# A change to a kernel

A Trainium2 kernel in Tile. Each change is traced through the code before it is run; then its result is given, and at the end why.

## The inputs

From the reference program:

~~~python
kernel_name = 'mk_macaron_d2_jaxref_r8_38b5b1'
~~~

The reference program's inputs, by name, type and shape:

~~~text
L0_attn_x: float32 [8, 256, 128]
L0_attn_w_q: float32 [128, 128]
L0_attn_w_k: float32 [128, 128]
L0_attn_w_v: float32 [128, 128]
L0_attn_w_o: float32 [128, 128]
L0_ffn_W_in: float32 [128, 128]
L0_ffn_in_norm_w: float32 [128]
L0_ffn_Wr: float32 [8, 128]
L0_ffn_expert_bias: float32 [8]
L0_ffn_Wg: float32 [8, 512, 128]
L0_ffn_Wu: float32 [8, 512, 128]
L0_ffn_Wd: float32 [8, 128, 512]
L0_ffn_enorm_w: float32 [8, 128]
L0_ffn_out_norm_w: float32 [128]
L0_ffn_W_out: float32 [128, 128]
L1_attn_W_uv: float32 [128, 256]
L1_attn_W_o: float32 [128, 128]
L1_attn_rpe_in_w: float32 [1, 32]
L1_attn_rpe_hid_w: float32 [3, 32, 32]
L1_attn_rpe_ln_g: float32 [3, 32]
L1_attn_rpe_ln_b: float32 [3, 32]
L1_attn_rpe_out_w: float32 [32, 128]
L1_attn_decay_gamma: float32 [128]
L1_ffn_W_r: float32 [128, 128]
L1_ffn_W_k: float32 [128, 128]
L1_ffn_W_v: float32 [128, 128]
L1_ffn_mu_r: float32 [128]
L1_ffn_mu_k: float32 [128]
~~~

## The kernel

This version passes the check below. Parts that the changes do not touch are left out, as marked.

~~~python
from contextlib import ExitStack
from functools import partial
import concourse.bass as bass
import concourse.tile as tile
from concourse import mybir
from concourse.bass import ts
from concourse.masks import make_identity
from concourse._compat import with_exitstack
F32 = mybir.dt.float32
AF = mybir.ActivationFunctionType
ALU = mybir.AluOpType
AX = mybir.AxisListType
PSUM = bass.MemoryType.PSUM
P = 128
B, S, D = 8, 256, 128
NCH = 4
TPC = 4
CT = TPC * P
H, HD = 16, 8
E, DFF = 8, 512
NFC = DFF // P
FEAT, LAYERS = 32, 3
RMS_EPS = 1.1920928955078125e-07
LN_EPS = 1e-05
GAMMA_LOW = 0.99
BIG = 1e30
I32 = mybir.dt.int32
NTOK = B * S
ROW = D + 1
# ... lines 30 to 37 stand in the diff
EARLY = (0, 4), (4, 4), (8, 4), (12, 4)
LATE = (0, 4), (4, 4), (8, 4), (12, 2), (14, 2)
WALL = 3 * DFF + D
NEXT = (
    "01021030210201301201023003120021021"
    "21110203301231200230013112030301131"
    "12203211210230320131222233313133203"
# ... lines 45 to 47 left out
TABLE = 2 * E + E * E + NSING * E + 2 * NT * E + NT + 3 * E
@with_exitstack
def macaron_kernel(ctx: ExitStack, tc: tile.TileContext, a: dict, out: bass.AP):
    nc = tc.nc
    const = ctx.enter_context(tc.tile_pool(name="const", bufs=1))
    resid = ctx.enter_context(tc.tile_pool(name="resid", bufs=1))
    norm = ctx.enter_context(tc.tile_pool(name="norm", bufs=2))
    small = ctx.enter_context(tc.tile_pool(name="small", bufs=4))
    xntp = ctx.enter_context(tc.tile_pool(name="xntp", bufs=4))
    banks = ctx.enter_context(ExitStack())
    psum = banks.enter_context(tc.tile_pool(name="psum", bufs=1, space=PSUM))
    turn = {"bank": 0, "pair": 0, "side": ("sa",)}
    def bank(name, tag=None):
        if tag is None or tag == "side":
            tags = ("sa", "sb", "px", "py", "pz") if tag is None else turn["side"]
            tag = tags[turn["bank"] % len(tags)]
            turn["bank"] += 1
        if tag[0] == "p":
            return bank_pair(name, tag)[:, 0, :]
        return psum.tile([P, 512], F32, tag=tag, name=name)
    def bank_pair(name, tag=None):
        if tag is None:
            tag = ("px", "py", "pz")[turn["pair"] % 3]
            turn["pair"] += 1
        return psum.tile([P, 2, 512], F32, tag=tag, name=name)
    ident = const.tile([P, P], F32, tag="ident", name="ident")
    make_identity(nc, ident)
    ln_eps = const.tile([P, 1], F32, tag="ln_eps", name="ln_eps")
    nc.gpsimd.memset(ln_eps, LN_EPS)
    mhalf = const.tile([P, 1], F32, tag="mhalf", name="mhalf")
# ... lines 78 to 83 stand in the diff
    def load_x(c):
        nc.sync.dma_start(xs[c], x_src[:, ts(c, TPC), :])
    def pack(name, widths, rows=P):
        t = const.tile([rows, sum(widths)], F32, tag=name, name=name)
        nc.sync.dma_start(t, a[name])
        cuts, o = [], 0
# ... lines 90 to 94 left out
    win, wr_t, inw, eb, tri, slot, base, order, owner, zrow, tokid = pack(
# ... lines 96 to 98 left out
    tokid = tokid.rearrange("p (t k) -> p t k", k=2).bitcast(I32)
    for c in range(1, NCH):
        load_x(c)
    ones = const.tile([P, P], F32, tag="ones", name="ones")
    nc.vector.memset(ones, 1.0)
    warm = const.tile([P, 1], F32, tag="warm", name="warm")
# ... lines 105 to 107 left out
    hss = [tc.dram_tile([HS_ROWS, ROW], F32, name=f"hs{f}") for f in range(2)]
# ... lines 109 to 128 left out
    def bc_last(ap, n):
        return ap.unsqueeze(len(ap.shape)).to_broadcast([*ap.shape, n])
# ... lines 131 to 135 left out
        nc.scalar.activation(dst, dst, AF.Sqrt, bias=eps, scale=1.0 / D)
        nc.vector.reciprocal(dst, dst)
    def both(*pieces):
        def run():
            for piece in pieces:
                piece()
        return run
    def keep_warm(out, n):
        for o in range(0, n, 4):
            m = min(4, n - o) * P
            nc.tensor.matmul(out[:, 0:m], ident, dft[:, 0, 0:m], start=True, stop=True)
    tf = const.tile([P, 4, D], F32, tag="tf", name="tf")
    filt = const.tile([P, 2, D], F32, tag="filt", name="filt")
    rpe = ctx.enter_context(tc.tile_pool(name="rpe", bufs=2))
    def filter_pieces():
        st = {}
# ... lines 152 to 157 left out
            bs = rpe.tile([P, 2, 6], F32, tag="st", name=f"rpe_st{l}")
# ... lines 159 to 167 left out
        def scaled(l):
# ... lines 169 to 174 left out
            row = [P, 2, FEAT]
# ... lines 176 to 178 left out
        def turned(name):
            src = st["hn"]
            pt = bank(f"prpe_{name}", "sa")[0:FEAT, 0:S]
            for i in range(2):
                nc.tensor.transpose(pt[:, ts(i, P)], src[:, i, :], ident)
            st["ht"] = rpe.tile([FEAT, S], F32, tag="ht", name=f"rpe_ht_{name}")
            nc.vector.tensor_copy(st["ht"], pt)
        def hidden(l):
            ph = bank(f"prh{l}", "sa")[:, 0 : 2 * FEAT].rearrange("p (i f) -> p i f", i=2)
            for i in range(2):
                nc.tensor.matmul(ph[:, i, :], st["ht"][:, ts(i, P)], rpe_hid[:, l, :], start=True, stop=True)
# ... lines 190 to 192 left out
        def last():
            pp = bank("prt", "sa")[:, 0 : 2 * D].rearrange("p (i d) -> p i d", i=2)
            for i in range(2):
                nc.tensor.matmul(pp[:, i, :], st["ht"][:, ts(i, P)], rpe_out, start=True, stop=True)
            nc.vector.tensor_copy(filt, pp)
        pieces = [first]
        for l in range(LAYERS):
            pieces += [
# ... lines 201 to 203 left out
                partial(hidden, l),
            ]
        return pieces + [partial(turned, "out"), last]
    def decay_pieces():
        st = {}
        def base_():
# ... lines 210 to 217 stand in the diff
                nc.scalar.activation(dec[:, i, :], st["lg"], AF.Exp, scale=idx_col[:, i : i + 1])
            nc.vector.tensor_mul(filt, filt, dec)
        def transform():
            pf = bank("ptf", "sb").rearrange("p (q d) -> p q d", q=4)
            for q in range(4):
                for i in range(2):
                    nc.tensor.matmul(
                        pf[:, q, :], dft[:, i, ts(q, P)], filt[:, i, :], start=(i == 0), stop=(i == 1)
                    )
            nc.vector.tensor_copy(tf, pf)
        return [base_, power, transform]
    win_r = const.tile([P, D + E], F32, tag="win_r", name="win_r")
    wmean = const.tile([P, 1], F32, tag="wmean", name="wmean")
    def fold_in():
        nc.vector.tensor_reduce(wmean, win, AX.X, ALU.add)
        nc.vector.tensor_scalar(wmean, wmean, 1.0 / D, None, ALU.mult)
        nc.vector.tensor_scalar(win, win, wmean, None, ALU.subtract)
        wrn = const.tile([P, E], F32, tag="wrn", name="wrn")
        nc.vector.tensor_scalar(wrn, wr_t, inw, None, ALU.mult)
        warm_i = bank("warm_i", "sb")
        for i in range(9):
            nc.tensor.matmul(warm_i[:, ts(i % 4, P)], ident, ident, start=True, stop=True)
        pwr = bank("pwr", "sa")[:, 0 : D + E]
# ... lines 241 to 243 left out
    wout_o = const.tile([P, D], F32, tag="wout_o", name="wout_o")
# ... lines 245 to 253 left out
    thr, upto, nth, tof, eof, tid, vals = cuts((2, E), (E, E), (NSING, E), (NT, E), (NT, E), (NT,), (3, E))
    hrows = [const.tile([P, TPC, 2, ROW], F32, tag=f"hrow{c}", name=f"hrow{c}") for c in range(NCH)]
    lsel = const.tile([P, NCH * TPC, 2], F32, tag="lsel", name="lsel")
    ahead = const.tile([P, NCH * TPC + 1, E], F32, tag="ahead", name="ahead")
    nc.vector.memset(ahead[:, 0, :], 0.0)
    def dispatch(f, i, parts, mp):
        t0, nt = parts[i]
        n = f"f{f}_{i}"
        st = {}
# ... lines 263 to 266 left out
        def turned():
            pt = bank(f"pxt_{n}", "sa")
# ... lines 269 to 305 left out
        def summed():
            ri = small.tile([P, nt], F32, tag="ri", name=f"ri_{n}")
            nc.vector.scalar_tensor_tensor(ri, st["ss"], 1.0 / D, st["z"], ALU.mult, ALU.add)
            if f == 0:
                nc.vector.tensor_copy(hrow[:, :, :, D].bitcast(I32), tokid[:, slots])
            if f == 0 or i >= len(parts) - 2:
                nc.scalar.activation(ri, ri, AF.Sqrt)
            else:
                power_of(ri, ri, mhalf.to_broadcast([P, nt]))
            st["ri"] = ri
# ... lines 316 to 318 left out
        def logits():
            st["lg"] = small.tile([P, nt, E], F32, tag="lg", name=f"lg_{n}")
            nc.vector.tensor_mul(st["lg"], st["u"][:, :, D : D + E], bc_last(st["ri"], E))
# ... lines 322 to 325 left out
        def choice(k):
            sh = [P, nt, E]
# ... lines 328 to 344 left out
        def ranked():
            sh, sh2 = [P, nt, E], [P, nt, 2, E]
# ... lines 347 to 351 left out
            nc.tensor.matmul(pr, ones, ahead[:, slots, :], start=False, stop=True)
            both = small.tile(sh2, F32, tag="both", name=f"both_{n}")
            nc.vector.tensor_mul(both, st["lg"].unsqueeze(2).to_broadcast(sh2), one)
            nc.vector.tensor_reduce(lsel[:, slots, :], both, AX.X, ALU.add)
            st["pr"], st["both"] = pr, both
        def placed():
            sh, sh2 = [P, nt, E], [P, nt, 2, E]
            one, pr, both = st["one"], st["pr"], st["both"]
            at = small.tile(sh, F32, tag="at_row", name=f"at_row_{n}")
            nc.vector.tensor_add(at, pr, base.unsqueeze(1).to_broadcast(sh))
            nc.vector.tensor_mul(both, at.unsqueeze(2).to_broadcast(sh2), one)
            pos = small.tile([P, nt, 2], F32, tag="pos", name=f"pos_{n}")
            nc.vector.tensor_reduce(pos, both, AX.X, ALU.add)
            st["posi"] = small.tile([P, nt, 2], I32, tag="posi", name=f"posi_{n}")
# ... lines 366 to 369 left out
        def rows(ts_=range(nt)):
            for t in ts_:
                if paced:
                    nc.vector.tensor_copy(st["posi"][:, t, :], st["pos"][:, t, :])
                for k in range(2):
                    ins = nc.gpsimd.indirect_dma_start(
                        out=hss[f],
                        out_offset=bass.IndirectOffsetOnAxis(ap=st["posi"][:, t, k : k + 1], axis=0),
                        in_=hrow[:, t, k, :],
                        in_offset=None,
# ... lines 380 to 385 stand in the diff
            start, places = both(summed, inverted, logits, scaled), both(ranked, placed)
            if i == 0:
                return both(turned, measured), *halves, lambda: None, start, *choices, places, rows
            return turned, *halves, measured, start, *choices, places, rows
        if i < len(parts) - 2:
            return turned, *halves, measured, summed, logits, scaled, *choices, both(ranked, placed), rows
        return turned, halves[0], measured, summed, inverted, logits, scaled, *choices, ranked, placed, rows
    def counts(f):
        pc = bank(f"pcnt_{f}", "sb")[:, 0:E]
        nc.tensor.matmul(pc, ones, ahead[:, NCH * TPC, :], start=True, stop=True)
        return pc
    def zeros(pc, mp):
        at = mp.tile([P, E], F32, tag="zat", name="zat", bufs=1)
        nc.vector.tensor_mul(at, pc, owner)
        row = mp.tile([P, 1], F32, tag="zsum", name="zsum", bufs=1)
        nc.vector.tensor_reduce(row, at, AX.X, ALU.add)
        word = mp.tile([P, 1], I32, tag="zword", name="zword", bufs=1)
        nc.vector.scalar_tensor_tensor(word, row, float(ROW), zrow, ALU.mult, ALU.add)
        ins = nc.gpsimd.indirect_dma_start(
            out=hss[0].rearrange("n w -> (n w)").unsqueeze(1),
            out_offset=bass.IndirectOffsetOnAxis(ap=word, axis=0),
            in_=blank[0],
            in_offset=None,
# ... lines 409 to 481 stand in the diff
        nc.sync.dma_start(dst, zeros_)
    def weigh_up(f, mp):
        g = mp.tile([P, NCH * TPC, 2], F32, tag="gates", name=f"gates_{f}", bufs=1)
        mx = mp.tile([P, NCH * TPC], F32, tag="gmx", name=f"gmx_{f}", bufs=1)
        nc.vector.tensor_reduce(mx, lsel, AX.X, ALU.max)
        nc.vector.tensor_sub(g, lsel, bc_last(mx, 2))
        nc.scalar.activation(g, g, AF.Exp)
        nc.vector.tensor_reduce(mx, g, AX.X, ALU.add)
# ... lines 490 to 510 stand in the diff
        def turn_rows(t):
            n, m = f"f{f}_{t}", blocks(t)
            pt = bank(f"pht_{n}", "sa")[:, 0 : m * P]
# ... lines 514 to 520 stand in the diff
            ph = (ph if m == 2 else ph[:, 0:1]).rearrange("p i (k t) -> p (i k) t", t=m * P)
            for k in range(NFC):
                nc.tensor.matmul(
                    ph[:, k, :], w[t][:, o + k * P : o + k * P + P], ht[t], start=True, stop=True
                )
            return ph
        def gate(t):
            pg = hidden(t, "pg", 0)
            sg = mp.tile([P, NFC, TT], F32, tag="sg", name=f"sg_f{f}_{t}", bufs=1)
            sg = sg[:, :, 0 : blocks(t) * P]
            nc.scalar.activation(sg, pg, AF.Silu)
            return sg
        def up(t, sg):
            pu = hidden(t, "pu", DFF)
            hg[t] = mp.tile([P, NFC, TT], F32, tag="hg", name=f"hg_f{f}_{t}", bufs=2)
            hg[t] = hg[t][:, :, 0 : blocks(t) * P]
            nc.vector.tensor_mul(hg[t], pu, sg)
        def down(t):
            n, m = f"f{f}_{t}", blocks(t)
            py = bank(f"py_{n}", "sb")[:, 0 : m * D].rearrange("p (s d) -> p s d", s=m)
            for s in range(m):
                for k in range(NFC):
                    nc.tensor.matmul(
                        py[:, s, :],
                        hg[t][:, k, ts(s, P)],
                        w[t][:, 2 * DFF + k * D : 2 * DFF + k * D + D],
# ... lines 547 to 564 stand in the diff
                    out_offset=bass.IndirectOffsetOnAxis(ap=idx[:, s : s + 1], axis=0),
                    in_=yrow[:, s, :],
                    in_offset=None,
                    bounds_check=2 * NTOK - 1,
                    oob_is_err=False,
# ... lines 570 to 575 stand in the diff
                for fetch in (fetch_rows, fetch_weights) if f else (fetch_weights, fetch_rows):
                    fetch(t)
            turn_rows(turns[0])
            for i, t in enumerate(turns):
                sg = gate(t)
                if i + 1 < n:
                    turn_rows(turns[i + 1])
                up(t, sg)
                if i < len(pieces):
                    pieces[i]()
                if i > 0:
                    down(turns[i - 1])
                if i + 3 < n:
# ... lines 589 to 598 stand in the diff
        here, own = slice(t0, t0 + nt), range(nt)
        st = {} if st is None else st
        def work_(tag, name):
            tag = {"A": "acc", "B": "at", "C": "sq"}[tag]
            return norm.tile([P, TPC, D], F32, tag=tag, name=f"{name}_{n}")
        work = work or work_
        half = half or (lambda tag, name: bank(f"{name}_{n}", "side"))
        my = {}
        def fetch():
            if "y" not in st:
                st["y"] = mp.tile([P, 2, TPC, ROW], F32, tag="y", name=f"y_{n}", bufs=4 if f else 2)
            for k in range(2):
                r = k * NTOK + c * CT + t0 * P
                src = y2[r : r + nt * P, :].rearrange("(t p) c -> p t c", p=P)
                nc.sync.dma_start(st["y"][:, k, here], src)
        def sums():
            my["cf"] = small.tile([P, 2, nt], F32, tag="cf", name=f"cf_{n}")
            y = st["y"][:, :, here, D]
            nc.vector.tensor_scalar(my["cf"], y, 1.0 / D, RMS_EPS, ALU.mult, ALU.add)
            power_of(my["cf"], my["cf"], mhalf.unsqueeze(2).to_broadcast([P, 2, nt]))
        def added():
            y, cf = st["y"][:, :, here], my["cf"]
            at = slice(c * TPC + t0, c * TPC + t0 + nt)
            nc.vector.tensor_mul(cf, cf, gates[:, at, :].rearrange("p t k -> p k t"))
            acc = work("A", "acc")
            for t in own:
                nc.scalar.activation(acc[:, t], y[:, 0, t, 0:D], AF.Copy, scale=cf[:, 0, t : t + 1])
            for t in own:
# ... lines 627 to 630 left out
        def turned():
            acc = my["acc"]
            pt = half("a", "pan")
            for t in own:
                nc.tensor.transpose(pt[:, ts(t, P)], acc[:, t, :], ident)
            my["at"] = work("B", "at").rearrange("p t d -> p (t d)")
            nc.scalar.copy(my["at"][:, 0 : nt * P], pt[:, 0 : nt * P])
            my["ss"] = small.tile([P, nt], F32, tag="ss", name=f"oss_{n}")
            sq = work("C", "osq")
            for t in own:
                nc.scalar.activation(sq[:, t], acc[:, t], AF.Square, accum_out=my["ss"][:, t : t + 1])
        def produced():
            ri = small.tile([P, nt], F32, tag="ri", name=f"ori_{n}")
            nc.vector.tensor_scalar(ri, my["ss"], 1.0 / D, RMS_EPS, ALU.mult, ALU.add)
            power_of(ri, ri, mhalf.to_broadcast([P, nt]))
            pp = half("b", "pout").rearrange("p (t d) -> p t d", t=TPC)
            for t in own:
                nc.tensor.matmul(pp[:, t, :], my["at"][:, ts(t, P)], wout_o, start=True, stop=True)
            my["ri"], my["pp"] = ri, pp
        def update():
            x = xs[c][:, here]
            for t in own:
                nc.vector.scalar_tensor_tensor(
                    x[:, t], my["pp"][:, t], my["ri"][:, t : t + 1], x[:, t], ALU.mult, ALU.add
                )
        return fetch, sums, added, turned, produced, update
    def stagger(chunks, lag):
        n = len(chunks[0])
        for s in range(lag * (len(chunks) - 1) + n):
# ... lines 660 to 673 stand in the diff
        blank.append(qks[0].rearrange("p i g s -> p (i g s)")[:, 0 : 16 * ROW])
        nc.vector.memset(blank[0], 0.0)
        vs = [hp.tile([P, TPC, H, 32], F32, tag=f"v{i}", name=f"v{i}") for i in range(2)]
        ms = [hp.tile([P, 2, H, 32], F32, tag=f"m{i}", name=f"m{i}") for i in range(2)]
        def constant_pieces():
            def lanes(t):
                tc.keep_in_program_order(nc.gpsimd.memset(t, 0.0))
                for gp in range(2):
                    col = (HD + 1) * gp + HD
                    ones_col = t[:, :, ts(gp, H // 2), col : col + 1]
                    tc.keep_in_program_order(nc.gpsimd.memset(ones_col, 1.0))
            def clear(t):
                tc.keep_in_program_order(nc.gpsimd.memset(t, 0.0))
            def ones_row(t):
                row = onehot.unsqueeze(2).to_broadcast([P, 4, CT])
                tc.keep_in_program_order(nc.gpsimd.tensor_copy(t, row))
            return (
                [partial(lanes, t) for t in vs]
# ... lines 692 to 694 left out
        def attention(mixing, leaving, filter_ends):
            scale = HD**-0.5
            with tc.tile_pool(name="at2", bufs=2, reuse_waits="tile") as a2:
                lns, normed, flat, qkc, osbs, ccs, cts, ess, tops = ({} for _ in range(9))
                def norm_sums(c, tiles=(0, TPC)):
                    t0, nt = tiles
                    st = small.tile([P, nt, 6], F32, tag="ast", name=f"ast_{c}_{t0}")
# ... lines 702 to 710 left out
                def norm_rows(c, tiles=(0, TPC)):
                    t0, nt = tiles
# ... lines 713 to 724 left out
                def turn_rows(c, tiles=(0, TPC)):
                    t0, nt = tiles
                    pt = bank(f"pxn_a_{c}_{t0}", "side")
# ... lines 728 to 732 left out
                def to_heads(c, tiles=(0, TPC), part=None):
                    t0, nt = tiles
                    m = nt * P
                    if part != 1:
                        qkc[c, t0] = a2.tile([P, 2, CT], F32, tag="qkc", name=f"qkc_{c}_{t0}")[:, :, 0:m]
# ... lines 738 to 761 left out
                def values(c, tiles=(0, TPC)):
                    t0, nt = tiles
# ... lines 764 to 770 left out
                def turn_back(b):
                    pt = bank(f"pot_{b}", "sa")
# ... lines 773 to 775 left out
                    pt = pt.rearrange("p (n e) -> p n e", e=32)
                    pt = pt[:, :, 0 : 2 * (HD + 1)].rearrange("p n (k d) -> p n k d", k=2)
# ... lines 778 to 781 left out
                def turn_heads(b):
                    pc = bank(f"pcc_{b}", "sa")[:, 0:S]
                    for i in range(2):
                        rows = ccs[b][:, ts(i, H // 2)].rearrange("p n k d -> p (n k d)")
# ... lines 786 to 812 left out
                def weights(s, jp):
                    b, g, c, col = place(s)
                    sc = bank_pair(f"ps_{s}_{jp}", "pz").rearrange("p j (i k) -> p j i k", i=2)
                    def product(i, jj):
                        r = lane(jj, jp)
                        nc.tensor.matmul(
                            sc[:, jj, i, :],
                            ks[c][r, g, col + i * P : col + (i + 1) * P],
                            tops[s][r, :],
                            start=True,
                            stop=True,
                        )
                    return sc, product
# ... lines 826 to 835 left out
                def turn_top(s):
                    b, g, c, col = place(s)
                    pt = bank_pair(f"pmt_{s}", "py")[:, 0, 0:S]
# ... lines 839 to 955 left out
                room = {}
# ... lines 957 to 994 left out
                for s in range(last + 3):
                    turn["side"] = ("sa", "pz") if s <= 1 else ("sa",)
                    new, old, older = s < last, 1 <= s <= last, 2 <= s <= last + 1
                    two = []
                    if older:
                        two.append(weights(s - 2, 1))
                    if new:
                        two.append(scores(s, 0))
                    side_by_side(*two)
                    if older:
                        power(s - 2, 1, two[0][0])
                    if old:
                        turn_top(s - 1)
                    for step in places_[s, "a"]:
                        step()
                    turn["side"] = ("sa", "pz") if s == 0 else ("sa",)
                    if new:
                        top(s, 0, two[-1][0])
                    two = []
                    if old:
                        two.append(weights(s - 1, 0))
                    if new:
                        two.append(scores(s, 1))
                    side_by_side(*two)
                    if old:
                        power(s - 1, 0, two[0][0])
                    if new:
                        top(s, 1, two[-1][0])
                    if older:
# ... lines 1024 to 1030 stand in the diff
            tc.tile_pool(name="banks", bufs=1, space=PSUM, reuse_waits="tile") as bp,
        ):
            def work(c, tag, name, shape=(P, TPC, D)):
                return wp.tile(list(shape), F32, tag=f"{tag}{c}", name=f"{name}_{c}")
            def half(c, tag, name):
                return bp.tile([P, 512], F32, tag=f"b{tag}{c}", name=f"{name}_{c}")
            def tokens(ap):
                return ap.rearrange("p (t d) -> p t d", t=TPC)
            def normed(c, n):
                st = {}
                def sums():
# ... lines 1042 to 1049 left out
                    nc.vector.tensor_scalar(rs, mv[:, :, 1], LN_EPS, None, ALU.add)
                    power_of(rs, rs, mhalf.to_broadcast([P, TPC]))
                    st["mv"], st["rs"] = mv, rs
                def rows():
                    off = small.tile([P, TPC], F32, tag="off", name=f"off_{n}_{c}")
                    nc.vector.scalar_tensor_tensor(
                        off, st["mv"][:, :, 0], -1.0, st["rs"], ALU.mult, ALU.mult
                    )
                    st["xn"] = work(c, "A", f"xn_{n}")
                    for t in range(TPC):
                        nc.scalar.activation(
# ... lines 1061 to 1063 left out
                            bias=off[:, t : t + 1],
                            scale=st["rs"][:, t : t + 1],
# ... lines 1066 to 1069 left out
                        nc.tensor.transpose(st["pt"][:, ts(t, P)], st["xn"][:, t, :], ident)
# ... lines 1071 to 1074 left out
            def channel_mix(c, n):
                st, steps = normed(c, n)
                def mixed():
                    pt = st["pt"].rearrange("p (b s) -> p b s", b=2)
# ... lines 1079 to 1107 left out
            def gated_conv(c):
                st, steps = normed(c, "g")
# ... lines 1110 to 1122 left out
                def gates():
# ... lines 1124 to 1139 left out
                def parts(part):
# ... lines 1141 to 1185 left out
            rest = [combine(1, c, gates, y2, wp, partial(work, c), partial(half, c)) for c in range(NCH)]
            for c in range(NCH):
                rest[c][0]()
            left = [
# ... lines 1190 to 1192 left out
            warm = half(NCH - 1, "b", "warm")
            keep_warm(warm, 42)
            for i, c in enumerate(map(int, NEXT)):
                next(left[c])()
                keep_warm(warm, WARM.get(i, 0))
            for c in range(NCH):
                store(c)
    def combined(f, gates, y2, gp):
        shared = {}
        units = [combine(f, 0, gates, y2, gp, tiles=(t, 2), st=shared) for t in (0, 2)]
        units += [combine(f, c, gates, y2, gp) for c in range(1, NCH)]
        for fetch, *_ in units[:3]:
            fetch()
        lists = [list(rest) for _, *rest in units]
        for after, ahead in ((1, 3), (2, 4)):
            lists[after][1] = both(lists[after][1], units[ahead][0])
        return lists
    EN = mybir.EngineType
    y2s = [tc.dram_tile([2 * NTOK, ROW], F32, name=f"y2{f}") for f in range(2)]
# ... lines 1212 to 1235 stand in the diff
    import numpy as np
    t = np.arange(S)[:, None]
    angle = np.pi * ((2 * np.arange(S)[None, :] + 1) * t % 1024) / 512.0
    dft = np.concatenate([np.cos(angle), -np.sin(angle)], axis=1)
    p = np.arange(P)[:, None]
    e = np.arange(E)
    tok = np.arange(NCH * TPC)[None, :, None] * P + p[:, :, None]
    tokid = np.concatenate([tok, tok + NTOK], axis=2).astype(np.int32).reshape(P, -1)
    i = np.arange(NSING)
    half = i % 2
    pair = np.concatenate([np.arange(NPAIR), NPAIR + i // 2])
    table = np.concatenate(
        [
            TT * e + P,
            TT * e,
# ... lines 1251 to 1253 left out
            np.tile(e, NT),
            TT * pair + P * np.concatenate([np.zeros(NPAIR), half]),
# ... lines 1256 to 1260 left out
    onehot = np.zeros((P, 1))
    onehot[HD::32] = 1.0
    return {
        "tri": p < p.T,
        "slot": np.concatenate([p, p + P], axis=1),
        "base": np.tile(REGION * e + 1, (P, 1)),
# ... lines 1267 to 1277 left out
def kernel(**inputs):
# ... lines 1279 to 1284 left out
    def heads(w):
        return w.reshape(4, 4, HD, D).transpose(3, 1, 0, 2).reshape(D, D)
    def rows(v):
# ... lines 1288 to 1359 left out
~~~

## The check

Each version is built for the chip and then run in the instruction-level simulator with its race detector on. The run must end, and the outputs must be finite and agree with the reference within bounds. A version can fail by a data race, a semaphore race, a deadlock, NaN or inf, wrong values, a read of memory that it has not written, or a refusal by the build. The simulator fills memory that was never written with NaN and refuses most reads of bytes that still belong to an earlier tile. Tile gives a tile its slot at its first write; tiles of one tag take their slots in the order in which the code first writes them, while other ready work may be reordered; a deadlock over slots is found when the kernel is built.

## Change 1, to the kernel above

~~~diff
--- before.py
+++ after.py
@@ -30,8 +30,13 @@
 TT = 256
 NPAIR, NSING = 15, 9
 NT = NPAIR + NSING
-TURNS = [0, 1, 2, 15, 3, 4, 5, 16, 6, 7, 8, 17, 9, 10, 18, 11, 12, 19, 13, 14, 20]
-MORE = [21, 22, 23]
+LEAD = 6
+LEADING = list(range(NT, NT + E))
+TURNS = (
+    [0, 1, 2, 15, 3, 4, 5, 16, 6, 7, 8, 17, 9, 10, 18, 11],
+    [0, 1, 2, 15, 3, 4, 5, 16, 6, 7, 8, 17, 9, 10, 18, 11, 12, 19, 13, 14, 20],
+)
+MORE = [12, 13, 14, 19, 20, 21, 22, 23], [21, 22, 23]
 REGION = NTOK + TT
 HS_ROWS = E * REGION + 1
 FAR = 1 << 20
@@ -78,6 +83,8 @@
     nc.gpsimd.memset(mhalf, -0.5)
     rms_eps = const.tile([P, 1], F32, tag="rms_eps", name="rms_eps")
     nc.gpsimd.memset(rms_eps, RMS_EPS)
+    half_low = const.tile([P, 1], F32, tag="half_low", name="half_low")
+    nc.gpsimd.memset(half_low, GAMMA_LOW + 0.5 * (1.0 - GAMMA_LOW))
     x_src = a["x"].rearrange("b (i p) c -> p (b i) c", p=P)
     out_dst = out.rearrange("b (i p) c -> p (b i) c", p=P)
     xs = [resid.tile([P, TPC, D], F32, tag=f"x{c}", name=f"x{c}") for c in range(NCH)]
@@ -210,8 +217,7 @@
             st["lg"] = rpe.tile([P, D], F32, tag="lg", name="lg")
             nc.scalar.activation(st["lg"], decay, AF.Tanh, scale=0.5)
             half = 0.5 * (1.0 - GAMMA_LOW)
-            nc.vector.tensor_scalar(st["lg"], st["lg"], half, GAMMA_LOW + half, ALU.mult, ALU.add)
-            nc.scalar.activation(st["lg"], st["lg"], AF.Ln)
+            nc.scalar.activation(st["lg"], st["lg"], AF.Ln, scale=half, bias=half_low)
         def power():
             dec = rpe.tile([P, 2, D], F32, tag="dec", name="dec")
             for i in range(2):
@@ -380,6 +386,8 @@
                     )
                     tc.declare_no_dep(ins.ins, group=f"hs{f}", reason="rows of their own")
                     tc.add_to_no_dep_group(f"hs{f}", ins.ins)
+                    if f == 0 and t0 + t >= LEAD:
+                        tc.declare_no_dep(ins.ins, group="lead", reason="full blocks, or not used")
                     tc.keep_in_program_order(ins)
         halves, choices = ([partial(p, i) for i in range(2)] for p in (product, choice))
         if f == 0:
@@ -409,73 +417,131 @@
         )
         tc.declare_no_dep(ins.ins, group="hs0", reason="rows of their own")
         tc.add_to_no_dep_group("hs0", ins.ins)
+        tc.declare_no_dep(ins.ins, group="lead", reason="full blocks, or not used")
         tc.keep_in_program_order(ins)
-    def table(f, pc, mp):
+    def leading(gp, mp, rows, yrows):
+        lead = {"w": {}, "hst": {}, "yrow": {}}
+        flags = gp.tile([P, 2, E], F32, tag="lflags", name="lflags", bufs=1)
+        masks = gp.tile([P, 3, E], I32, tag="lmasks", name="lmasks", bufs=1)
+        idx = gp.tile([P, E], I32, tag="lidx", name="lidx", bufs=1)
+        lead["taken"], lead["base"], lead["masks"], lead["idx"] = flags[:, 0], flags[:, 1], masks, idx
+        def weights(e):
+            lead["w"][NT + e] = mp.tile([P, WALL], F32, tag="w", name=f"w_lead_{e}", bufs=4)
+            nc.sync.dma_start(lead["w"][NT + e], a["wall"][e, :, :])
+        def flagged():
+            pc = bank("plead", "sb")[:, 0:E]
+            nc.tensor.matmul(pc, ones, ahead[:, LEAD, :], start=True, stop=True)
+            full = float(P)
+            nc.vector.scalar_tensor_tensor(masks[:, 2], pc, full, base, ALU.is_ge, ALU.mult)
+            nc.vector.tensor_scalar(flags[:, 0], pc, full, full, ALU.is_ge, ALU.mult)
+            nc.vector.tensor_scalar(masks[:, 0], pc, full, float(FAR - 1), ALU.is_ge, ALU.mult)
+            nc.vector.tensor_scalar(masks[:, 1], pc, full, float(FAR), ALU.is_lt, ALU.mult)
+            nc.vector.tensor_add(flags[:, 1], flags[:, 0], base)
+        def read():
+            for e in range(E):
+                row = nc.values_load(
+                    masks[0:1, 2, e : e + 1], engines=[mybir.EngineType.SP], min_val=0, max_val=HS_ROWS - TT
+                )
+                hst = rows[:, e * ROW : e * ROW + ROW].unsqueeze(1)
+                ins = nc.sync.dma_start(
+                    hst, hss[0][bass.ds(row, P), :].rearrange("(s p) c -> p s c", p=P)
+                )
+                tc.add_to_no_dep_group("lead", ins.ins)
+                lead["hst"][NT + e] = hst
+                lead["yrow"][NT + e] = yrows[:, e * ROW : e * ROW + ROW].unsqueeze(1)
+        return lead, weights, flagged, read
+    def table(f, pc, mp, lead=None, scratch=None):
         def t_(shape, name, dt=F32):
             return mp.tile(shape, dt, tag=f"tab_{name}", name=f"tab_{name}_{f}", bufs=1)
         cnt = t_([P, E], "cnt")
-        nc.vector.tensor_copy(cnt, pc)
-        sh2 = [P, 2, E, E]
-        over = t_(sh2, "over")
-        for k in range(2):
-            nc.vector.tensor_tensor(
-                over[:, k], bc_last(cnt, E), thr[:, k : k + 1, :].to_broadcast([P, E, E]), ALU.is_gt
-            )
+        over = t_([P, 2, E, E], "over")
         num = t_([P, 2, E], "num")
-        nc.vector.tensor_reduce(num, over, AX.X, ALU.add)
-        nc.vector.tensor_sub(num[:, 1], num[:, 1], num[:, 0])
-        for k in range(2):
-            nc.vector.tensor_mul(over[:, k], num[:, k : k + 1, :].to_broadcast([P, E, E]), upto)
         cum = t_([P, 2, E], "cum")
-        nc.vector.tensor_reduce(cum, over, AX.X, ALU.add)
-        sh = [P, NT, E]
+        sh, sho = [P, NT, E], [P, NSING, E]
         room = t_([P, max(NT, 3 * NSING) * E], "room")
         le = room[:, 0 : NT * E].rearrange("p (t e) -> p t e", e=E)
-        nc.vector.tensor_tensor(le, cum[:, 0:1, :].to_broadcast(sh), tof, ALU.is_le)
+        own = room[:, 0 : 3 * NSING * E].rearrange("p (i k e) -> p i k e", k=3, e=E)
         has = t_([P, 3, NT], "has")
         et, j, valid = (has[:, k, :] for k in range(3))
-        nc.vector.tensor_reduce(et, le, AX.X, ALU.add)
-        nc.vector.tensor_mul(le, le, num[:, 0:1, :].to_broadcast(sh))
-        nc.vector.tensor_reduce(j, le, AX.X, ALU.add)
-        nc.vector.scalar_tensor_tensor(j, j, -float(TT), tid, ALU.mult, ALU.add)
-        nc.vector.tensor_scalar(valid, et, float(E), None, ALU.is_lt)
-        nc.vector.tensor_mul(has[:, 0:2, :], has[:, 0:2, :], has[:, 2:3, :].to_broadcast([P, 2, NT]))
         spare = t_([P, 1], "spare")
-        nc.vector.tensor_scalar(spare, cum[:, 0, E - 1 : E], -float(NPAIR), 0.0, ALU.add, ALU.max)
-        nc.vector.scalar_tensor_tensor(
-            cum[:, 1, :], spare.to_broadcast([P, E]), 2.0, cum[:, 1, :], ALU.mult, ALU.add
-        )
         odd = t_([P, NSING, E], "odd")
-        sho = [P, NSING, E]
-        nc.vector.tensor_tensor(odd, cum[:, 1:2, :].to_broadcast(sho), nth, ALU.is_equal)
-        nc.vector.tensor_mul(odd, odd, num[:, 1:2, :].to_broadcast(sho))
-        nc.vector.tensor_scalar(vals[:, 1, :], num[:, 0, :], float(TT), None, ALU.mult)
-        own = room[:, 0 : 3 * NSING * E].rearrange("p (i k e) -> p i k e", k=3, e=E)
-        for k in range(3):
-            nc.vector.tensor_mul(own[:, :, k, :], odd, vals[:, k : k + 1, :].to_broadcast(sho))
         single = t_([P, NSING, 3], "single")
-        nc.vector.tensor_reduce(single, own, AX.X, ALU.add)
-        nc.vector.tensor_add(
-            has[:, :, NPAIR:], has[:, :, NPAIR:], single.rearrange("p i k -> p k i")
-        )
         tab = t_([P, 2, NT + 1], "tab", I32)
-        nc.vector.tensor_copy(tab[:, 1, 0:NT], et)
         row = t_([P, NT], "row")
-        nc.vector.scalar_tensor_tensor(row, et, float(REGION), j, ALU.mult, ALU.add)
-        nc.vector.tensor_scalar(tab[:, 0, 0:NT], row, 1.0, None, ALU.add)
-        nc.vector.tensor_tensor(le, bc_last(et, E), eof, ALU.is_equal)
-        nc.vector.tensor_mul(le, le, cnt.unsqueeze(1).to_broadcast(sh))
         left = t_([P, NT], "left")
-        nc.vector.tensor_reduce(left, le, AX.X, ALU.add)
-        nc.vector.tensor_mul(left, left, valid)
-        nc.vector.tensor_sub(left, left, j)
         free = t_([P, NT, 2], "free")
-        nc.vector.tensor_tensor(free, bc_last(left, 2), slot.unsqueeze(1).to_broadcast([P, NT, 2]), ALU.is_le)
         far = t_([P, 2, NT, 2], "far", I32)
-        nc.vector.tensor_scalar(far[:, 0], free, -float(FAR - 1), float(FAR - 1), ALU.mult, ALU.add)
-        nc.vector.tensor_scalar(far[:, 1], free, float(FAR), None, ALU.mult)
-        nc.vector.tensor_copy(tab[:, 0, NT:], cum[:, 1, E - 1 : E])
-        return tab, far
+        def counted():
+            if lead:
+                nc.vector.tensor_sub(cnt, pc, lead["taken"])
+            else:
+                nc.vector.tensor_copy(cnt, pc)
+            for k in range(2):
+                nc.vector.tensor_tensor(
+                    over[:, k], bc_last(cnt, E), thr[:, k : k + 1, :].to_broadcast([P, E, E]), ALU.is_gt
+                )
+            nc.vector.tensor_reduce(num, over, AX.X, ALU.add)
+            nc.vector.tensor_sub(num[:, 1], num[:, 1], num[:, 0])
+        def summed():
+            for k in range(2):
+                nc.vector.tensor_mul(over[:, k], num[:, k : k + 1, :].to_broadcast([P, E, E]), upto)
+            nc.vector.tensor_reduce(cum, over, AX.X, ALU.add)
+            nc.vector.tensor_tensor(le, cum[:, 0:1, :].to_broadcast(sh), tof, ALU.is_le)
+            nc.vector.tensor_reduce(et, le, AX.X, ALU.add)
+        def paired():
+            nc.vector.tensor_mul(le, le, num[:, 0:1, :].to_broadcast(sh))
+            nc.vector.tensor_reduce(j, le, AX.X, ALU.add)
+            nc.vector.scalar_tensor_tensor(j, j, -float(TT), tid, ALU.mult, ALU.add)
+            nc.vector.tensor_scalar(valid, et, float(E), None, ALU.is_lt)
+            nc.vector.tensor_mul(has[:, 0:2, :], has[:, 0:2, :], has[:, 2:3, :].to_broadcast([P, 2, NT]))
+        def spared():
+            nc.vector.tensor_scalar(spare, cum[:, 0, E - 1 : E], -float(NPAIR), 0.0, ALU.add, ALU.max)
+            nc.vector.scalar_tensor_tensor(
+                cum[:, 1, :], spare.to_broadcast([P, E]), 2.0, cum[:, 1, :], ALU.mult, ALU.add
+            )
+            nc.vector.tensor_tensor(odd, cum[:, 1:2, :].to_broadcast(sho), nth, ALU.is_equal)
+            nc.vector.tensor_mul(odd, odd, num[:, 1:2, :].to_broadcast(sho))
+            nc.vector.tensor_scalar(vals[:, 1, :], num[:, 0, :], float(TT), None, ALU.mult)
+        def singled():
+            for k in range(3):
+                nc.vector.tensor_mul(own[:, :, k, :], odd, vals[:, k : k + 1, :].to_broadcast(sho))
+            nc.vector.tensor_reduce(single, own, AX.X, ALU.add)
+            nc.vector.tensor_add(
+                has[:, :, NPAIR:], has[:, :, NPAIR:], single.rearrange("p i k -> p k i")
+            )
+        def named():
+            nc.vector.tensor_copy(tab[:, 1, 0:NT], et)
+            if lead:
+                at = scratch[:, 0 : NT * E].rearrange("p (t e) -> p t e", e=E)
+                nc.vector.tensor_tensor(le, bc_last(et, E), eof, ALU.is_equal)
+                nc.vector.tensor_mul(at, le, lead["base"].unsqueeze(1).to_broadcast(sh))
+                nc.vector.tensor_reduce(row, at, AX.X, ALU.add)
+                nc.vector.tensor_tensor(tab[:, 0, 0:NT], row, j, ALU.add)
+            else:
+                nc.vector.scalar_tensor_tensor(row, et, float(REGION), j, ALU.mult, ALU.add)
+                nc.vector.tensor_scalar(tab[:, 0, 0:NT], row, 1.0, None, ALU.add)
+                nc.vector.tensor_tensor(le, bc_last(et, E), eof, ALU.is_equal)
+            singles, pairs = sum(t >= NPAIR for t in TURNS[f]), sum(t < NPAIR for t in TURNS[f])
+            if lead:
+                nc.vector.tensor_scalar(spare, cum[:, 0, E - 1 : E], -float(pairs), 0.0, ALU.add, ALU.max)
+                nc.vector.scalar_tensor_tensor(
+                    tab[:, 0, NT:], cum[:, 1, E - 1 : E], -float(singles), spare, ALU.add, ALU.max
+                )
+            else:
+                nc.vector.tensor_scalar(
+                    tab[:, 0, NT:], cum[:, 1, E - 1 : E], -float(singles), 0.0, ALU.add, ALU.max
+                )
+        def bounded():
+            nc.vector.tensor_mul(le, le, cnt.unsqueeze(1).to_broadcast(sh))
+            nc.vector.tensor_reduce(left, le, AX.X, ALU.add)
+            nc.vector.tensor_mul(left, left, valid)
+            nc.vector.tensor_sub(left, left, j)
+            nc.vector.tensor_tensor(
+                free, bc_last(left, 2), slot.unsqueeze(1).to_broadcast([P, NT, 2]), ALU.is_le
+            )
+            nc.vector.tensor_scalar(far[:, 0], free, -float(FAR - 1), float(FAR - 1), ALU.mult, ALU.add)
+            nc.vector.tensor_scalar(far[:, 1], free, float(FAR), None, ALU.mult)
+        return tab, far, [counted, summed, paired, spared, singled, named, bounded]
     def clear_rows(e, zeros_):
         row = 1 + e * REGION
         dst = hss[1][row : row + NTOK, :].rearrange("(p r) w -> p (r w)", p=P)
@@ -490,21 +556,26 @@
         nc.vector.reciprocal(mx, mx)
         nc.vector.tensor_mul(g, g, bc_last(mx, 2))
         return g
-    def experts(f, tab, far, y2, mp, pieces):
+    def experts(f, tab, far, y2, mp, pieces, lead=None):
         SP = mybir.EngineType.SP
-        hst, w, ht, hg = {}, {}, {}, {}
+        ht, hg = {}, {}
+        hst, w = (lead["hst"], lead["w"]) if lead else ({}, {})
         def blocks(t):
             return 2 if t < NPAIR else 1
         def fetch_weights(t):
             n = f"f{f}_{t}"
+            if t >= NT:
+                return t in w or lead["weights"](t - NT)
             e = nc.values_load(tab[0:1, 1, t : t + 1], engines=[SP], min_val=0, max_val=E - 1)
             w[t] = mp.tile([P, WALL], F32, tag="w", name=f"w_{n}", bufs=4)
             wall = a["wall"][bass.ds(e, 1), :, :].rearrange("o p f -> p (o f)")
-            ends = (0, DFF, 2 * DFF, WALL) if f and t == TURNS[0] else (0, WALL)
+            ends = (0, DFF, 2 * DFF, WALL) if f and t == TURNS[f][0] else (0, WALL)
             for o, end in zip(ends, ends[1:]):
                 nc.sync.dma_start(w[t][:, o:end], wall[:, o:end])
         def fetch_rows(t):
             n, m = f"f{f}_{t}", blocks(t)
+            if t in hst:
+                return
             row = nc.values_load(tab[0:1, 0, t : t + 1], engines=[SP], min_val=1, max_val=HS_ROWS - TT)
             hst[t] = mp.tile([P, 2, ROW], F32, tag="hst", name=f"hst_{n}", bufs=4)[:, 0:m]
             nc.sync.dma_start(hst[t], hss[f][bass.ds(row, m * P), :].rearrange("(s p) c -> p s c", p=P))
@@ -514,7 +585,10 @@
             for s in range(m):
                 nc.tensor.transpose(pt[:, ts(s, P)], hst[t][:, s, 0:D], ident)
             ht[t] = mp.tile([P, TT], F32, tag="ht", name=f"ht_{n}", bufs=2)[:, 0 : m * P]
-            nc.vector.tensor_scalar(ht[t], pt, inw, None, ALU.mult)
+            if t >= NT:
+                nc.scalar.activation(ht[t], pt, AF.Copy, scale=inw)
+            else:
+                nc.vector.tensor_scalar(ht[t], pt, inw, None, ALU.mult)
         def hidden(t, name, o):
             m = blocks(t)
             ph = bank_pair(f"{name}_f{f}_{t}")
@@ -547,18 +621,22 @@
                         start=(k == 0),
                         stop=(k == NFC - 1),
                     )
-            yrow = mp.tile([P, 2, ROW], F32, tag="yrow", name=f"yrow_{n}", bufs=2)[:, 0:m]
+            if t < NT:
+                yrow = mp.tile([P, 2, ROW], F32, tag="yrow", name=f"yrow_{n}", bufs=2)[:, 0:m]
+                idx = mp.tile([P, 2], I32, tag="idx", name=f"idx_{n}", bufs=3)[:, 0:m]
+                keep, set_ = (far[:, k, t, 0:m] for k in range(2))
+            else:
+                e = t - NT
+                yrow, idx = lead["yrow"][t], lead["idx"][:, e : e + 1]
+                keep, set_ = (lead["masks"][:, k, e : e + 1] for k in range(2))
             sq = mp.tile([P, 2, D], F32, tag="ysq", name=f"ysq_{n}", bufs=2)
             for s in range(m):
                 nc.scalar.activation(sq[:, s], py[:, s], AF.Square, accum_out=yrow[:, s, D : D + 1])
             nc.vector.tensor_mul(
                 yrow[:, :, 0:D], py, w[t][:, 3 * DFF : WALL].unsqueeze(1).to_broadcast([P, m, D])
             )
-            idx = mp.tile([P, 2], I32, tag="idx", name=f"idx_{n}", bufs=3)[:, 0:m]
-            nc.vector.tensor_tensor(
-                idx, hst[t][:, :, D].bitcast(I32), far[:, 0, t, 0:m], ALU.bitwise_and
-            )
-            nc.vector.tensor_tensor(idx, idx, far[:, 1, t, 0:m], ALU.bitwise_or)
+            nc.vector.tensor_tensor(idx, hst[t][:, :, D].bitcast(I32), keep, ALU.bitwise_and)
+            nc.vector.tensor_tensor(idx, idx, set_, ALU.bitwise_or)
             for s in range(m):
                 ins = nc.gpsimd.indirect_dma_start(
                     out=y2,
@@ -570,6 +648,8 @@
                 )
                 tc.declare_no_dep(ins.ins, group=f"y2{f}", reason="rows of their own")
                 tc.add_to_no_dep_group(f"y2{f}", ins.ins)
+                if t >= NT:
+                    tc.keep_in_program_order(ins)
         def work(turns, pieces):
             n = len(turns)
             for t in turns[:3]:
@@ -589,10 +669,10 @@
                     fetch_rows(turns[i + 3])
                     fetch_weights(turns[i + 3])
             down(turns[-1])
-        work(TURNS, pieces)
-        used = nc.values_load(tab[0:1, 0, NT : NT + 1], min_val=0, max_val=NSING)
-        with tc.If(used > len(TURNS) - NPAIR):
-            work(MORE, [])
+        work((LEADING if lead else []) + TURNS[f], pieces)
+        used = nc.values_load(tab[0:1, 0, NT : NT + 1], min_val=0, max_val=NT)
+        with tc.If(used > 0):
+            work(MORE[f], [])
     def combine(f, c, gates, y2, mp, work=None, half=None, tiles=(0, TPC), st=None):
         t0, nt = tiles
         n = f"f{f}_{c}_{t0}"
@@ -660,14 +740,41 @@
             for c, stages in enumerate(chunks):
                 if 0 <= s - lag * c < n:
                     stages[s - lag * c]()
-    def run_experts(f, pc, y2, gp, pieces):
-        with tc.tile_pool(name=f"moe{f}", bufs=2, reuse_waits="tile") as mp:
-            tab, far = table(f, pc or counts(f), gp)
-            if f:
-                keep_warm(bank("warm_t", "pz"), 34)
-            gates = weigh_up(f, gp) if f else None
-            experts(f, tab, far, y2, mp, pieces)
-        return gates or weigh_up(f, gp)
+    def first_experts(parts, gp, pieces, heads_):
+        with tc.tile_pool(name="moe0", bufs=2, reuse_waits="tile") as mp:
+            flat = [t.rearrange("p t h d -> p (t h d)") for t in heads_]
+            lead, lead["weights"], flagged, read = leading(gp, mp, *flat)
+            for e in range(4):
+                lead["weights"](e)
+            found = {}
+            def counted():
+                found["pc"] = counts(0)
+                zeros(found["pc"], gp)
+            i = LEAD // TPC
+            parts[i][-2] = both(parts[i][-2], flagged)
+            rows = parts[i][-1]
+            parts[i][-1] = both(
+                partial(rows, range(LEAD % TPC)), read, partial(rows, range(LEAD % TPC, TPC))
+            )
+            decays = decay_pieces()
+            parts[-1][4] = both(parts[-1][4], decays[0])
+            parts[-1][-1] = both(counted, parts[-1][-1])
+            stagger(parts, 4)
+            tab, far, steps = table(0, found["pc"], gp, lead, flat[0][:, E * ROW :])
+            steps[0]()
+            steps = [*steps[1:5], both(*steps[5:7])]
+            steps += [lambda: None] * (E - len(steps))
+            experts(0, tab, far, y2s[0], mp, steps + pieces, lead)
+        return weigh_up(0, gp), decays[1:]
+    def second_experts(gp):
+        with tc.tile_pool(name="moe1", bufs=2, reuse_waits="tile") as mp:
+            tab, far, steps = table(1, counts(1), gp)
+            for step in steps:
+                step()
+            keep_warm(bank("warm_t", "pz"), 34)
+            gates = weigh_up(1, gp)
+            experts(1, tab, far, y2s[1], mp, [])
+        return gates
     def heads(hp):
         qks = [hp.tile([P, 2, 4, CT], F32, tag=f"qk{i}", name=f"qk{i}") for i in range(2)]
         qs, ks = [t[:, 0] for t in qks], [t[:, 1] for t in qks]
@@ -1024,7 +1131,7 @@
                         average(s - 2)
                     for step in places_[s, "b"]:
                         step()
-        return constant_pieces, attention
+        return constant_pieces, attention, vs
     def tail(gates, y2):
         with (
             tc.tile_pool(name="work", bufs=1, reuse_waits="tile") as wp,
@@ -1212,24 +1319,16 @@
     with tc.manual_schedule(engines={EN.PE, EN.DVE, EN.Activation, EN.SP}):
         with tc.tile_pool(name="rows0", bufs=2) as gp:
             with tc.tile_pool(name="heads", bufs=1, reuse_waits="tile") as hp:
-                constant_pieces, attention = heads(hp)
+                constant_pieces, attention, vs = heads(hp)
                 fold_in()
                 parts = [[*dispatch(0, i, EARLY, gp)] for i in range(len(EARLY))]
-                found = {}
-                def counted():
-                    found["pc"] = counts(0)
-                    zeros(found["pc"], gp)
-                parts[-1][-1] = both(counted, parts[-1][-1])
-                stagger(parts, 4)
-                decays = decay_pieces()
-                decays[0]()
                 early = filter_pieces()
                 idle = [fold_out, fold_mu, *constant_pieces()]
                 idle += [lambda: None] * (len(early) - len(idle))
-                gates = run_experts(0, found["pc"], y2s[0], gp, [both(*two) for two in zip(early, idle)])
+                gates, decays = first_experts(parts, gp, [both(*two) for two in zip(early, idle)], vs)
                 mixed = combined(0, gates, y2s[0], gp)
-                attention(mixed, [dispatch(1, i, LATE, gp) for i in range(len(LATE))], decays[1:])
-            gates = run_experts(1, None, y2s[1], gp, [])
+                attention(mixed, [dispatch(1, i, LATE, gp) for i in range(len(LATE))], decays)
+            gates = second_experts(gp)
             banks.close()
             tail(gates, y2s[1])
 def _constants():
~~~

### Trace

1. The hunks in order.
 - Constants: `LEAD = 6`, `LEADING` = 24..31, `TURNS` and `MORE` become one tuple per layer.
 - `half_low`: a new [P,1] constant, used as the `Ln` bias with `scale=half`.
 - `rows`: f=0 scatters with t0+t >= 6 get the no-dependency group "lead"; so does the `zeros` scatter.
 - `leading`: new `lflags`, `lmasks`, `lidx` in gp, weights in tag "w", one matmul into "sb", and eight SP reads of `hss[0]`.
 - `table`: split into seven steps, with the lead variant using `scratch`.
 - `experts`: leading blocks take `hst` and `yrow` from lead, and `ht` through ScalarE.
 - `run_experts`: replaced by `first_experts` and `second_experts`. `heads` also returns `vs`.

2. Trip counts. For f=0, `(LEADING if lead else []) + TURNS[f]` has 8+16 = 24 turns. Pairs in `TURNS[0]` are 0..11 (12) and singles 15..18 (4). `MORE[0]` holds 12, 13, 14 and 19..23, so all 24 are covered once. For f=1 the turns hold 15 pairs and 6 singles, and `MORE[1]` holds 21..23. The old test was used > 21-15 = 6; the new one is cum-6 > 0, which is the same.

3. Are any pieces lost? `if i < len(pieces): pieces[i]()` runs at most 24. `steps` becomes four single steps plus `both(named, bounded)`, padded to 8. The filter list is `first`, three layers, then two. Lines 201-203 are left out; at one entry per line there are 1+3*4+2 = 15, so 23 in all. That fits, subject to those lines.

4. Is the table ready before its first reader? The first regular turn, 0, has list index 8, so its fetch runs at i=5. `named` and `bounded` run at i=4, ahead of it in program order. `steps[0]` runs before `experts`, and summed, paired, spared, singled at i=0..3. `far` is first needed by `down(0)` at i=9. Closed by `steps = [*steps[1:5], both(*steps[5:7])]`.

5. Do overlays inside the table survive? `le` and `own` share `room`. `paired` ends its use of `le` before `singled` writes `own`; `single` is reduced before `named` rewrites `le`. `named` multiplies into `at`, not `le`, so `bounded` still finds the equality mask. `at` needs NT*E = 192 floats; `vs[0]` has 4*16*32 = 2048, and the scratch starts at 8*129 = 1032. It fits.

6. Arithmetic of the remainder. `cnt` = total minus 128 per taken expert; `lead["base"]` = 128*taken+base; row = base+j. A block therefore starts behind the leading block. `left` compares the reduced `cnt` with j, consistently. An invalid turn gets et=0, j=0: row 129 if expert 0 is taken. `zeros` clears 16 rows from each of 16 partitions per expert, by its `16 * ROW` source, so 256 rows behind the count; relative rows 128..383 are then written. The overflow flag is max(cum1-4, pairs-12), positive whenever a turn of `MORE[0]` is occupied.

7. Which count does `flagged` use? `ahead[:, LEAD, :]` with `ahead[:, 0]` zero and `ahead[:, 16]` the total: index 6 is the prefix over tiles 0..5. Part 1 covers tiles 4..7, and its `ranked` reads `ahead[:, slots, :]`, so index 6 is written by then; `flagged` is appended to stage `[-2]`, placed after `ranked`. The matmul lands in "sb", [P,8], and DVE consumes it at once. Each DVE operation takes at most one PSUM input, with `base` in SBUF; the Trainium skill's PSUM page allows only one PSUM tensor input.

8. Stage indices. A part with i>0 has nine entries: turned, two halves, measured, start, two choices, places, rows. So `parts[-1][4]` is start, `[-2]` places, `[-1]` rows. With lag 4, part 1's stage 7 comes at s=11 and its rows at s=12, part 2's rows at s=16. The call order is thus tiles 0..5 scattered, `read`, tiles 6 and 7, and later tiles.

9. Do the lead reads see finished data? The reads come after scatters 0..5, which do not have the "lead" declaration, so a normal read-after-write dependency on `hss[0]` holds. The declaration is only on scatters with t0+t >= 6 and on `zeros`, against reads placed in the group. For a taken expert, later positions are base+128 or more, while the read covers base..base+127. The bytes are disjoint and nothing need order them.

10. What if an expert has under 128 of the first 768 tokens? Then masks[:,2] is 0 and the read starts at row 0, where the old reads declared `min_val=1`. Who writes row 0? Region writes start at row 1; lines 109 to 128 are left out, so this stays open. If expert 0 itself is not taken, rows 1..127 could also meet a concurrent scatter. The trigger depends on data: 1536 choices over eight experts average 192, and 128 is a shortfall of a third. Roughly balanced random routing has a spread of about 20, so this is unlikely but not excluded.

11. Masking. Taken: keep = FAR-1, set = 0, and `idx` is the token slot. Not taken: keep = 0, set = FAR, beyond `bounds_check`, and dropped. FAR is 2^20, exact in fp32. The slices are [P,1] against `hst[t][:, :, D]` of [P,1], all int32.

12. Storage lent by `vs`. `vs[0]` receives the eight rows by DMA; `vs[1]` is written by the Square accumulator and the DVE multiply before its scatter reads it. Could the later `lanes` memset destroy them? `lanes(vs[0])` is `idle[2]`, so piece index 10. The last lead, list index 7, goes through `down` at i=8. Its DVE and PE reads, and its Pool scatter marked `keep_in_program_order`, precede the memset, and the accesses are on the same tile, so dependencies cover completion. `vs[1]` follows at 11. The scratch use at i=4 also precedes.

13. Slots of "w", four buffers. Weights 24..27 are loaded before `stagger`; fetches at i=0 find them in `w`. At i=1, `down(24)` precedes `fetch_weights(28)`, which takes slot 0. The same shift holds to 31 and on to turn 0 at i=5, after `down(28)`. The tag's write order matches code order, and each `down` that frees a slot stands ahead of the fetch that takes it, so no slot cycle arises. `hst` with four buffers starts at turn 0, with at most four live.

14. The bank of the total count. `counts(0)` takes "sb" at the start of the last rows stage. `zeros` and then `steps[0]` read it before the first `down` takes "sb". The decay piece at part 3's stage 4, s=16, comes before `counts` at s=20.

15. New ScalarE operands: `Copy` with a [P,1] `scale` also appears in `added`; `Ln` takes a float scale and the [P,1] bias that Pool writes at setup. ln(half*x+GAMMA_LOW+half) is the old expression. Added gp space is 64+96+32 bytes, small.

16. Weighing. Riskiest new access: the early read `hss[0][bass.ds(row, P), :]` beside undeclared-order scatters. It is closed by the test `pc` >= 128 together with the prefix position, provided every expert is taken; the untaken path via row 0 is the remaining hazard, first as an unwritten read. Forecast: the version passes.

Verdict before the run: it passes the check (chance of passing: 73 in 100).

### Result

The version produced NaN or inf.

~~~text
NonfiniteError: hs0_102 has 129 nan elements, 0.78125%
~~~

## Trying a fix

Step 10 found this. The 129 NaN elements are one `ROW` among 128 rows of `hs0_102`, 0.78125%: never-written row 0, read when `masks[:, 2]` is 0. Raising it to 1 leaves expert 0's unfinished rows exposed; 128 spare zero rows are safe for every expert.

~~~diff
--- before.py
+++ after.py
@@ -113,5 +113,5 @@
         nc.scalar.activation(warm, rms_eps, AF.Sqrt)
     root_table()
-    hss = [tc.dram_tile([HS_ROWS, ROW], F32, name=f"hs{f}") for f in range(2)]
+    hss = [tc.dram_tile([HS_ROWS + P, ROW], F32, name=f"hs{f}") for f in range(2)]
     (tabc,) = pack("pack2", [TABLE])
     idx_col, onehot, lanes8, rpe_in, rpe_g, rpe_b, onw, wout_t = pack(
@@ -433,5 +433,7 @@
             nc.tensor.matmul(pc, ones, ahead[:, LEAD, :], start=True, stop=True)
             full = float(P)
-            nc.vector.scalar_tensor_tensor(masks[:, 2], pc, full, base, ALU.is_ge, ALU.mult)
+            nc.vector.tensor_scalar(flags[:, 1], base, -float(HS_ROWS), None, ALU.add)
+            nc.vector.scalar_tensor_tensor(flags[:, 1], pc, full, flags[:, 1], ALU.is_ge, ALU.mult)
+            nc.vector.tensor_scalar(masks[:, 2], flags[:, 1], float(HS_ROWS), None, ALU.add)
             nc.vector.tensor_scalar(flags[:, 0], pc, full, full, ALU.is_ge, ALU.mult)
             nc.vector.tensor_scalar(masks[:, 0], pc, full, float(FAR - 1), ALU.is_ge, ALU.mult)
@@ -441,5 +443,5 @@
             for e in range(E):
                 row = nc.values_load(
-                    masks[0:1, 2, e : e + 1], engines=[mybir.EngineType.SP], min_val=0, max_val=HS_ROWS - TT
+                    masks[0:1, 2, e : e + 1], engines=[mybir.EngineType.SP], min_val=1, max_val=HS_ROWS
                 )
                 hst = rows[:, e * ROW : e * ROW + ROW].unsqueeze(1)
@@ -781,4 +783,5 @@
         blank.append(qks[0].rearrange("p i g s -> p (i g s)")[:, 0 : 16 * ROW])
         nc.vector.memset(blank[0], 0.0)
+        nc.sync.dma_start(hss[0][HS_ROWS : HS_ROWS + P, :], blank[0][:, 0:ROW])
         vs = [hp.tile([P, TPC, H, 32], F32, tag=f"v{i}", name=f"v{i}") for i in range(2)]
         ms = [hp.tile([P, 2, H, 32], F32, tag=f"m{i}", name=f"m{i}") for i in range(2)]
~~~

A taken expert still reads from `base`; an untaken one reads rows `HS_ROWS` to `HS_ROWS + P - 1`, zeroed before any scatter and outside every region. Its index still becomes `FAR`. All values stay exact in fp32, and `flags[:, 1]` is rewritten afterwards. The larger tensor could upset a left-out use of its shape, and a later race could have been hidden by the NaN. Neither looks likely. Chance of passing: 80 in 100.

The patched version passed the check.

The passing run confirms that the fallback start was the fault; it was not run on a chip. It does not show alone that the read row was row 0, and "never-written" goes beyond the printed lines, since lines 109 to 128 are left out. For the check the patch cures the fault: untaken experts read zeroed rows that no scatter touches, also when expert 0 is untaken. It gives up 128 rows in each `hss` tensor, adds one write before the first scatter, and keeps the early reads.

## Why change 1 failed

The deciding rule is the check's own: memory that was never written holds NaN, and the outcome of a read counts even where its result is later masked. Before the change, `fetch_rows` took its rows from the table, which names no row below 1, and it ran after all scatters and `zeros`; each block began within an expert's count or at row 1, so with the 256 rows of `zeros` behind the count its reads stayed on written rows. By the code an untaken block's index becomes `FAR`, which `bounds_check=2 * NTOK - 1` with `oob_is_err=False` drops.

On a chip. Only the checker objects to this; by the code and the pages no harm to the result on a chip follows (not run).

The trace in hindsight. Step 10 found the very access and then let it go as "unlikely but not excluded". It assumed balanced routing with a spread of about 20. For independent balanced top-two choices the spread over 768 tokens is about 12, and nothing printed makes the routing balanced.

It also left row 0's writer open. Lines 109 to 128 are left out, but the printed ones already pointed one way: `base` begins at 1, `clear_rows` writes `hss[1]` from row 1, and the scatter `zeros` comes after `read`.

Step 11 showed that the untaken block's results are dropped, but this check objects at the read. Step 16 named the right hazard and still forecast a pass. Step 9 holds for the taken experts, of which it speaks. Step 10's second hazard, expert 0 untaken, was not shown by a run; by the code the patched version removes it as well.

To carry over. When a speculative read gets a fallback address for the untaken case, check that every row at that address has been written before the read, even if the result is later masked. A guess that the case is rare should not close the question when the input decides it.
